# A layer of causal softmax attention, gated feed-forward and linear attention

A Trainium2 kernel in raw Bass, and a series of changes to it. Each change is traced through the code, then its result is given.

The kernel keeps `x` (2048 rows of 128) in SBUF and runs five hand-written engine streams that only semaphores order; `wave` staggers the stages over four chunks of 512 rows. Queries and keys are split into three BF16 parts, stored to DRAM and reloaded as rows of `kk` and `qq`, so that one matmul gives the score with its position bias and shift. For each chunk and each group of four heads, the tensor engine writes scores into PSUM banks 0 to 5, the scalar engine puts exponentials into three slots of `probs`, the vector engine masks them, and the tensor engine sums into bank 6. The vector engine copies bank 6 into `ot` and raises `ot_ready`; `turn_sums` then transposes `ot` into bank 7, and `normalize` divides into `att`. The gated feed-forward, the linear attention and a second pass of the feed-forward follow in the same wave style before `x` is stored.

## The inputs

The reference program's inputs, by name, type and shape:

~~~text
L0_attn_a_x: float32 [1, 2048, 128]
L0_attn_a_W_Q: float32 [128, 128]
L0_attn_a_W_K: float32 [128, 128]
L0_attn_a_W_V: float32 [128, 128]
L0_attn_a_W_O: float32 [128, 128]
L0_attn_b_w_qkv: float32 [384, 128]
L0_attn_b_w_out: float32 [128, 128]
L0_ffn_W_r: float32 [128, 128]
L0_ffn_W_k: float32 [128, 128]
L0_ffn_W_v: float32 [128, 128]
L0_ffn_mu_r: float32 [128]
L0_ffn_mu_k: float32 [128]
~~~

## The kernel

This version passes the check below.

~~~python
from contextlib import ExitStack
import numpy as np
import concourse.bass as bass
from concourse import mybir
F32 = mybir.dt.float32
BF16 = mybir.dt.bfloat16
I32 = mybir.dt.int32
ALU = mybir.AluOpType
ACT = mybir.ActivationFunctionType
AX = mybir.AxisListType
RMAX = bass.bass_isa.ReduceOp.max
P = 128
T = 2048
D = 128
H = 16
HD = D // H
TILES = T // P
CH = 512
NCH = T // CH
TPC = CH // P
G = H // 4
EPS = 1e-5
PARTS = 3
PAIR_ROWS = PARTS * PARTS * HD
POS_ROWS = 12
SHIFT_ROW = 96
ROWS = SHIFT_ROW + PARTS
CONST_ROWS = ROWS - PAIR_ROWS
SHIFT = 32.0
V1 = HD + 1
VPAD = 24
W_Q, W_K, W_V, W_O, W_R, W_KK, W_VV, W_QKV, W_OUT, MU_R, MU_K = (
    0, 128, 256, 384, 512, 640, 768, 896, 1280, 1408, 1409)
N_W = 1410
C_ID, C_TRI, C_BLK, C_HM, C_CQ, C_SQ, C_CK, C_SK = 0, 128, 256, 384, 400, 528, 656, 784
N_C = 912
def program(nc, x_in, w_in, c_in, cb_in, krow_in, qrow_in, out):
    with ExitStack() as ctx:
        def sb(name, shape, dt):
            return ctx.enter_context(nc.sbuf_tensor(name, shape, dt))
        def sem(name):
            return ctx.enter_context(nc.semaphore(name))
        ps = ctx.enter_context(nc.psum_tensor("ps", [P, 8, CH], F32))
        kk = sb("kk", [P, H * T], BF16)
        qq = sb("qq", [P, H * T], BF16)
        probs = sb("probs", [P, 3 * 4 * CH], F32)
        x = sb("x", [P, TILES, D], F32)
        vaug = sb("vaug", [P, TILES, H * V1 + VPAD], F32)
        vgrp_area = sb("vgrp_area", [P, 1280], F32)
        vgrp = vgrp_area[:, 0:TILES * (4 * V1 + VPAD)].rearrange("p (t v) -> p t v", t=TILES)
        ot = sb("ot", [P, G * CH], F32)
        att = sb("att", [P, TILES * D], F32)
        w = sb("w", [P, N_W], F32)
        cs = sb("cs", [P, N_C], F32)
        cb = sb("cb", [P, 2 * P], BF16)
        stats = sb("stats", [P, TPC, 6], F32)
        mv = sb("mv", [P, 2, TPC, 2], F32)
        veps = sb("veps", [P, 2, TPC], F32)
        rstd = sb("rstd", [P, 2, TPC], F32)
        neghalf = sb("neghalf", [P, TPC], F32)
        norms = sb("norms", [H, 2, NCH], F32)
        norm2 = sb("norm2", [H, 2], F32)
        bound = sb("bound", [H, 1], F32)
        bound_all = sb("bound_all", [H, 1], F32)
        flag = sb("flag", [1, 1], I32)
        warm = sb("warm", [P, 2], F32)
        negmax = sb("negmax", [P, H * TILES], F32)
        nmt = sb("nmt", [P, 2, 2, P], F32)
        nmp = sb("nmp", [P, 2, PARTS, P], BF16)
        omu = sb("omu", [P, 2], F32)
        rden = sb("rden", [P, 2, 64], F32)
        kvb = sb("kvb", [P, D + H], F32)
        ksum = sb("ksum", [P, 1], F32)
        xt_a = probs[:, 0:T]
        xh_a = probs[:, 2048:3072].rearrange("p (b n) -> p b n", b=2)
        qf = probs[:, 3072:4096].rearrange("p (b n) -> p b n", b=2)
        kf = probs[:, 4096:5120].rearrange("p (b n) -> p b n", b=2)
        res = probs[:, 5120:6144].rearrange("p (b n) -> p b n", b=2)
        sq = vgrp_area[:, 0:2 * CH].rearrange("p (b n) -> p b n", b=2)
        qparts = ot[:, :].bitcast(BF16)[:, 0:2 * PARTS * CH].rearrange("p (b j n) -> p b j n", b=2, j=PARTS)
        kparts = att[:, :].bitcast(BF16)[:, 0:2 * PARTS * CH].rearrange("p (b j n) -> p b j n", b=2, j=PARTS)
        kk32 = kk[:, :].bitcast(F32)
        qq32 = qq[:, :].bitcast(F32)
        area = [kk32[:, T * i:T * (i + 1)] for i in range(8)] + [qq32[:, T * i:T * (i + 1)] for i in range(5)]
        (att_t, xh, prev_r, prev_k, mix_r, mix_k, relu_k, kact, exp_r, one_r, xt_b, q_act, qft) = area
        k_rot, k_exp, k_relu, k_feat = exp_r, one_r, relu_k, kact
        q_rot, q_exp, q_relu, q_feat = prev_r, prev_k, mix_r, mix_k
        heads_out = mix_k
        rot_tmp = q_act
        xt_f = qq32[:, 5 * T:6 * T + 1]
        vb = qq32[:, 6 * T + 8:6 * T + 8 + TILES * (D + 1)].rearrange("p (t n) -> p t n", t=TILES)
        qs = nc.dram_tensor("qs", [PARTS, H, HD, T], BF16, kind="Internal").ap()
        ks = nc.dram_tensor("ks", [PARTS, H, HD, T], BF16, kind="Internal").ap()
        ms = nc.dram_tensor("ms", [2, P, PARTS, P], BF16, kind="Internal").ap()
        def sems(names):
            return [sem(s) for s in names.split()]
        x_loaded = [sem(f"x_loaded{n}") for n in range(NCH)]
        qk_loaded = [sem(f"qk_loaded{n}") for n in range(NCH)]
        w_loaded, c_loaded, rows_loaded, pieces_out, stored = sems("w_loaded c_loaded rows_loaded pieces_out stored")
        pool_ready, dve_step = sems("pool_ready dve_step")
        ln_var, ln_rstd, xh_ready, xt_psum, xt_ready = (
            [sem(f"{s}{i}") for i in range(4)] for s in ("ln_var", "ln_rstd", "xh_ready", "xt_psum", "xt_ready"))
        qkv_psum, qk_sbuf, hi_ready, res_ready, mid_ready, parts_ready, v_ready = sems(
            "qkv_psum qk_sbuf hi_ready res_ready mid_ready parts_ready v_ready")
        norm_psum, norm_ready, squares, bound_ready, all_max, flag_ready, g_scores, g_max, g_turned, g_parts, g_stored, g_rows, g_step = sems(
            "norm_psum norm_ready squares bound_ready all_max flag_ready g_scores g_max g_turned g_parts g_stored g_rows g_step")
        s_done, exp_done, mask_done, pv_done, v_staged, ot_ready, o_turned, o_norm = sems(
            "s_done exp_done mask_done pv_done v_staged ot_ready o_turned o_norm")
        att_psum, att_ready, y_psum, y_added = sems("att_psum att_ready y_psum y_added")
        shifted, mixed, fk_psum, fr_psum, relu_ready, exp_r_ready, one_ready, kact_ready, fv_psum, f_added = sems(
            "shifted mixed fk_psum fr_psum relu_ready exp_r_ready one_ready kact_ready fv_psum f_added")
        bqkv_psum, bv_ready, rot_ready, feat_act, feat_ready, qft_psum, qft_ready, kv_psum, kv_ready = sems(
            "bqkv_psum bv_ready rot_ready feat_act feat_ready qft_psum qft_ready kv_psum kv_ready")
        n_psum, n_ready, nt_psum, nt_ready, y2_psum, y2_added = sems("n_psum n_ready nt_psum nt_ready y2_psum y2_added")
        ident = cs[:, C_ID:C_ID + P]
        block = ctx.enter_context(nc.Block())
        def kbs(c):
            return TPC * (c + 1)
        def kbs_before(c):
            return sum(G * kbs(i) for i in range(c))
        def reuse(c, per_kb, slot):
            return min((per_kb * kbs(i) - 1 - slot) % 3 for i in (c, max(c - 1, 0)))
        def at_least(eng, s, count):
            if count > 0:
                eng.wait_ge(s, count)
        def cols(n):
            return slice(CH * n, CH * (n + 1))
        def tiles(n):
            return slice(TPC * n, TPC * (n + 1))
        def wave(stages):
            last = max(lag for lag, _ in stages)
            for s in range(NCH + last):
                for lag, stage in sorted(stages, key=lambda x: -x[0]):
                    if 0 <= s - lag < NCH:
                        stage(s - lag)
        LN1, LN2, LN3, LN4 = range(4)
        @block.sync
        def _(sp):
            xd = x_in.rearrange("(t p) d -> p t d", p=P)
            for n in range(NCH):
                sp.dma_start(x[:, tiles(n), :], xd[:, tiles(n), :]).then_inc(x_loaded[n], 16)
                if n == 0:
                    sp.dma_start(cs[:, :], c_in).then_inc(c_loaded, 16)
                    sp.dma_start(w[:, :], w_in).then_inc(w_loaded, 16)
            sp.dma_start(cb[:, :], cb_in.bitcast(BF16)).then_inc(rows_loaded, 16)
            sp.dma_start(kk[PAIR_ROWS:ROWS, :], krow_in.bitcast(BF16)).then_inc(rows_loaded, 16)
            sp.dma_start(qq[PAIR_ROWS:ROWS, :], qrow_in.bitcast(BF16)).then_inc(rows_loaded, 16)
            kk3 = kk[:, :].rearrange("p (h t) -> p h t", h=H)
            qq3 = qq[:, :].rearrange("p (h t) -> p h t", h=H)
            for n in range(NCH):
                sp.wait_ge(parts_ready, 2 * (n + 1))
                sp.dma_start(qs.rearrange("j h d t -> (h d) j t")[:, :, cols(n)], qparts[:, n % 2]).then_inc(pieces_out, 16)
                sp.dma_start(ks.rearrange("j h d t -> (h d) j t")[:, :, cols(n)], kparts[:, n % 2]).then_inc(pieces_out, 16)
                sp.wait_ge(pieces_out, 32 * (n + 1))
                for j in range(PARTS):
                    for i in range(PARTS):
                        r = HD * (PARTS * j + i)
                        sp.dma_start(qq3[r:r + HD, :, cols(n)],
                                     qs[j].rearrange("h d t -> d h t")[:, :, cols(n)]).then_inc(qk_loaded[n], 16)
                        sp.dma_start(kk3[r:r + HD, :, cols(n)],
                                     ks[i].rearrange("h d t -> d h t")[:, :, cols(n)]).then_inc(qk_loaded[n], 16)
            sp.wait_ge(flag_ready, 1)
            small = sp.value_load(flag[0:1, 0:1], min_val=0, max_val=1)
            with sp.If(small == 0):
                sp.wait_ge(g_parts, 2)
                sp.dma_start(ms.rearrange("a p j q -> p a (j q)"), nmp[:, :, :, :].rearrange("p a j q -> p a (j q)")).then_inc(g_stored, 16)
                sp.wait_ge(g_stored, 16)
                sp.dma_start(qq[SHIFT_ROW:ROWS, :].rearrange("j (r q) -> j r q", q=P), ms.rearrange("a p j q -> j (a p) q")).then_inc(g_rows, 16)
            od = out.rearrange("(t p) d -> p t d", p=P)
            for n in range(NCH):
                sp.wait_ge(f_added, NCH + n + 1)
                sp.dma_start(od[:, tiles(n), :], x[:, tiles(n), :]).then_inc(stored, 16)
            sp.wait_ge(stored, 16 * NCH)
        @block.gpsimd
        def _(pool):
            nc.gpsimd.memset(neghalf[:], -0.5).then_inc(pool_ready, 1)
            nc.gpsimd.memset(vaug[:], 1.0).then_inc(pool_ready, 1)
            pool.wait_ge(pool_ready, 1)
            def rstd_of(l, n):
                pool.wait_ge(ln_var[l], n + 1)
                nc.gpsimd.tensor_tensor(rstd[:, n % 2], veps[:, n % 2], neghalf[:], ALU.pow).then_inc(ln_rstd[l], 1)
            def middle_parts(n):
                for s, pt in ((0, qparts), (1, kparts)):
                    pool.wait_ge(res_ready, 2 * n + s + 1)
                    nc.gpsimd.tensor_copy(pt[:, n % 2, 1], res[:, s]).then_inc(mid_ready, 1)
            wave([(0, lambda n: rstd_of(LN1, n)), (2, middle_parts)])
            pool.wait_ge(bound_ready, 1)
            nc.gpsimd.partition_all_reduce(bound_all[:], bound[:], H, RMAX).then_inc(all_max, 1)
            def one_plus(f, n):
                pool.wait_ge(exp_r_ready, NCH * f + n + 1)
                nc.gpsimd.tensor_scalar(one_r[:, cols(n)], exp_r[:, cols(n)], 1.0, 1.0, ALU.mult, ALU.add).then_inc(one_ready, 1)
            wave([(1, lambda n: rstd_of(LN2, n)), (4, lambda n: one_plus(0, n)), (5, lambda n: rstd_of(LN3, n))])
            wave([(2, lambda n: rstd_of(LN4, n)), (5, lambda n: one_plus(1, n))])
        @block.scalar
        def _(act):
            act.wait_ge(pool_ready, 1)
            nc.scalar.activation(warm[:, 0:1], neghalf[:, 0:1], ACT.Exp).then_inc(exp_done, 3)
            def turned(psum, ready, n, bank, dst):
                act.wait_ge(psum, n + 1)
                nc.scalar.copy(dst, ps[:, bank, :]).then_inc(ready, 1)
            def take_qk(n):
                act.wait_ge(qkv_psum, n + 1)
                if n >= 2:
                    act.wait_ge(parts_ready, 2 * (n - 1))
                    act.wait_ge(pieces_out, 32 * (n - 1))
                nc.scalar.mul(qf[:, n % 2], ps[:, 4, :], float(HD) ** -0.5).then_inc(qk_sbuf, 1)
                nc.scalar.copy(kf[:, n % 2], ps[:, 5, :]).then_inc(qk_sbuf, 1)
                act.wait_ge(qk_sbuf, 2 * n + 2)
                nc.scalar.copy(qparts[:, n % 2, 0], qf[:, n % 2]).then_inc(hi_ready, 1)
                nc.scalar.copy(kparts[:, n % 2, 0], kf[:, n % 2]).then_inc(hi_ready, 1)
                for s, full in enumerate((qf, kf)):
                    at_least(act, norm_psum, n)
                    nc.scalar.square(sq[:, s], full[:, n % 2]).then_inc(squares, 1)
            wave([(1, lambda n: turned(xt_psum[LN1], xt_ready[LN1], n, 2 + n % 2, xt_a[:, cols(n)])), (2, take_qk)])
            def exps(c, g):
                k0 = g * kbs(c) + kbs_before(c)
                for kb in range(kbs(c)):
                    w0 = max(0, kb - TPC * c) * P
                    slot = probs[:, kb % 3 * 4 * CH:(kb % 3 + 1) * 4 * CH].rearrange("p (h q) -> p h q", h=4)
                    for u in range(2):
                        n = 2 * kb + u
                        if u == 0:
                            act.wait_ge(pv_done, k0 + (kb + 1 if kb >= 3 else 3 - reuse(c, 1, kb)))
                        act.wait_ge(s_done, k0 * 2 + n + 1)
                        nc.scalar.activation(slot[:, 2 * u:2 * u + 2, w0:CH], ps[:, 2 * (n % 3):2 * (n % 3) + 2, w0:CH],
                                             ACT.Exp).then_inc(exp_done, 1)
            for c in range(NCH):
                with act.Fori(0, G) as g:
                    exps(c, g)
            def shift(f, n):
                act.wait_ge(xt_ready[(LN2, LN4)[f]], n + 1)
                nc.scalar.activation(prev_r[:, cols(n)], xt_f[:, cols(n)], ACT.Copy, scale=omu[:, 0:1]).then_inc(shifted, 1)
                nc.scalar.activation(prev_k[:, cols(n)], xt_f[:, cols(n)], ACT.Copy, scale=omu[:, 1:2]).then_inc(shifted, 1)
            def gate(f, n, bank):
                act.wait_ge(fk_psum, NCH * f + n + 1)
                nc.scalar.activation(relu_k[:, cols(n)], ps[:, bank, :], ACT.Relu).then_inc(relu_ready, 1)
                act.wait_ge(fr_psum, NCH * f + n + 1)
                nc.scalar.activation(exp_r[:, cols(n)], ps[:, bank + 1, :], ACT.Exp, scale=-1.0).then_inc(exp_r_ready, 1)
            def take_v(n):
                act.wait_ge(bqkv_psum, n + 1)
                nc.scalar.copy(vb[:, tiles(n), 0:D], ps[:, 4, :].rearrange("p (t d) -> p t d", t=TPC)).then_inc(bv_ready, 1)
            def feature_parts(n):
                for s, (src, e, r) in enumerate(((q_rot, q_exp, q_relu), (k_rot, k_exp, k_relu))):
                    act.wait_ge(rot_ready, 2 * n + s + 1)
                    nc.scalar.activation(e[:, cols(n)], src[:, cols(n)], ACT.Exp).then_inc(feat_act, 1)
                    nc.scalar.activation(r[:, cols(n)], src[:, cols(n)], ACT.Relu).then_inc(feat_act, 1)
            wave([(0, lambda n: turned(att_psum, att_ready, n, 0, att_t[:, cols(n)])),
                  (2, lambda n: turned(xt_psum[LN2], xt_ready[LN2], n, 2, xt_f[:, 1 + CH * n:1 + CH * (n + 1)])),
                  (3, lambda n: shift(0, n)),
                  (4, lambda n: gate(0, n, 3)),
                  (6, lambda n: turned(xt_psum[LN3], xt_ready[LN3], n, 0, xt_b[:, cols(n)])),
                  (7, take_v),
                  (8, feature_parts),
                  (9, lambda n: turned(qft_psum, qft_ready, n, 2, qft[:, cols(n)]))])
            wave([(1, lambda n: turned(nt_psum, nt_ready, n, 2, att_t[:, cols(n)])),
                  (3, lambda n: turned(xt_psum[LN4], xt_ready[LN4], n, 4, xt_f[:, 1 + CH * n:1 + CH * (n + 1)])),
                  (4, lambda n: shift(1, n)),
                  (5, lambda n: gate(1, n, 5))])
        @block.vector
        def _(dve):
            steps = [0]
            def then(ins):
                steps[0] += 1
                ins.then_inc(dve_step, 1)
                dve.wait_ge(dve_step, steps[0])
            def ln_stats(l, n):
                for j in range(TPC):
                    ins = nc.vector.bn_stats(stats[:, j, :], x[:, TPC * n + j, :])
                then(ins)
                for j in range(TPC):
                    ins = nc.vector.bn_aggr(mv[:, n % 2, j, :], stats[:, j, :])
                then(ins)
                nc.vector.tensor_scalar(veps[:, n % 2], mv[:, n % 2, :, 1], EPS, None, ALU.add).then_inc(ln_var[l], 1)
            def ln_apply(l, n, dst):
                dve.wait_ge(ln_rstd[l], n + 1)
                for j in range(TPC):
                    ins = nc.vector.tensor_scalar(dst[:, P * j:P * (j + 1)], x[:, TPC * n + j, :], mv[:, n % 2, j, 0:1],
                                                  rstd[:, n % 2, j:j + 1], ALU.subtract, ALU.mult)
                ins.then_inc(xh_ready[l], 1)
            def ln1_stats(n):
                dve.wait_ge(x_loaded[n], 16)
                ln_stats(LN1, n)
            def ln1_apply(n):
                if n >= 2:
                    dve.wait_ge(xt_psum[LN1], n - 1)
                ln_apply(LN1, n, xh_a[:, n % 2])
            def split(n):
                dve.wait_ge(qkv_psum, n + 1)
                dve.wait_ge(pool_ready, 2)
                nc.vector.tensor_copy(
                    vaug[:, tiles(n), 0:H * V1].rearrange("p t (h v) -> p t h v", h=H)[:, :, :, 0:HD],
                    ps[:, 6, :].rearrange("p (t h v) -> p t h v", t=TPC, h=H)).then_inc(v_ready, 1)
                for s, (full, pt) in enumerate(((qf, qparts), (kf, kparts))):
                    dve.wait_ge(hi_ready, 2 * n + s + 1)
                    if n >= 1:
                        dve.wait_ge(parts_ready, 2 * n - 1 + s)
                        dve.wait_ge(mid_ready, 2 * n - 1 + s)
                    nc.vector.tensor_tensor(res[:, s], full[:, n % 2], pt[:, n % 2, 0], ALU.subtract).then_inc(res_ready, 1)
                for s, pt in enumerate((qparts, kparts)):
                    dve.wait_ge(mid_ready, 2 * n + s + 1)
                    nc.vector.tensor_tensor(pt[:, n % 2, 2], res[:, s], pt[:, n % 2, 1], ALU.subtract).then_inc(parts_ready, 1)
            def norm_max(n):
                dve.wait_ge(norm_psum, n + 1)
                nc.vector.tensor_reduce(norms[:, :, n:n + 1], ps[0:H, 0:2, :], AX.X, ALU.max).then_inc(norm_ready, 1)
            dve.wait_ge(w_loaded, 16)
            nc.vector.tensor_scalar(omu[:, :], w[:, MU_R:MU_K + 1], -1.0, 1.0, ALU.mult, ALU.add)
            wave([(0, ln1_stats), (1, ln1_apply), (2, split), (3, norm_max)])
            dve.wait_ge(norm_ready, NCH)
            then(nc.vector.tensor_reduce(norm2[:, :], norms[:, :, :], AX.X, ALU.max))
            nc.vector.tensor_tensor(bound[:, :], norm2[:, 0:1], norm2[:, 1:2], ALU.mult).then_inc(bound_ready, 1)
            dve.wait_ge(all_max, 1)
            nc.vector.tensor_scalar(flag[0:1, 0:1], bound_all[0:1, 0:1], SHIFT ** 2, None, ALU.is_le).then_inc(flag_ready, 1)
            dve.wait_ge(flag_ready, 1)
            small = dve.value_load(flag[0:1, 0:1], min_val=0, max_val=1)
            with dve.If(small == 0):
                nc.vector.memset(warm[:, 1:2], 0.0).then_inc(g_max, 2)
                for qb in range(TILES):
                    with dve.Fori(0, H // 2) as hp:
                        for i in range(2):
                            dve.wait_ge(g_scores, hp * 2 + (H * qb + i + 1))
                            nq = -(-(qb + 1) * P // CH)
                            nc.vector.tensor_reduce(negmax[:, bass.ds(hp * (2 * TILES) + (i * TILES + qb), 1)],
                                                    ps[:, 4 * i:4 * i + 4, :].rearrange("p b n -> p (b n)")[:, 0:(qb + 1) * P],
                                                    AX.X, ALU.max, negate=True).then_inc(g_max, 1)
                for a in range(2):
                    dve.wait_ge(g_turned, a + 1)
                    n1, n2, n3 = (nmp[:, a, j, :] for j in range(PARTS))
                    full, rest = nmt[:, a, 0, :], nmt[:, a, 1, :]
                    nc.vector.tensor_copy(full, ps[:, a, 0:P]).then_inc(g_step, 1)
                    dve.wait_ge(g_step, 4 * a + 1)
                    nc.vector.tensor_copy(n1, full).then_inc(g_step, 1)
                    dve.wait_ge(g_step, 4 * a + 2)
                    nc.vector.tensor_tensor(rest, full, n1, ALU.subtract).then_inc(g_step, 1)
                    dve.wait_ge(g_step, 4 * a + 3)
                    nc.vector.tensor_copy(n2, rest).then_inc(g_step, 1)
                    dve.wait_ge(g_step, 4 * a + 4)
                    nc.vector.tensor_tensor(n3, rest, n2, ALU.subtract).then_inc(g_parts, 1)
            def group(c, g):
                k0 = g * kbs(c) + kbs_before(c)
                dve.wait_ge(pv_done, k0 + 3)
                src = vaug[:, 0:kbs(c), bass.ds(g * (4 * V1), 4 * V1)]
                nc.vector.tensor_copy(vgrp[:, 0:kbs(c), 0:4 * V1], src).then_inc(v_staged, 1)
                for j in range(TPC):
                    kb = TPC * c + j
                    slot = probs[:, kb % 3 * 4 * CH:(kb % 3 + 1) * 4 * CH].rearrange("p (h q) -> p h q", h=4)[:, :, P * j:P * (j + 1)]
                    dve.wait_ge(exp_done, k0 * 2 + (3 + 2 * (kb + 1)))
                    nc.vector.tensor_tensor(slot, slot, cs[:, C_TRI:C_TRI + P].unsqueeze(1).broadcast_to([P, 4, P]),
                                            ALU.min).then_inc(mask_done, 1)
                dve.wait_ge(pv_done, k0 + (3 + kbs(c)))
                nc.vector.tensor_copy(ot[:, bass.ds(g * CH, CH)], ps[:, 6, :]).then_inc(ot_ready, 1)
            def normalize(c):
                for j in range(TPC):
                    t = TPC * c + j
                    dve.wait_ge(o_turned, t + 1)
                    if t >= 2:
                        dve.wait_ge(o_norm, t - 1)
                    sums = ps[:, 7, :].rearrange("p (h r) -> p h r", h=H)
                    inv = rden[:, j % 2, 0:H]
                    then(nc.vector.reciprocal(inv, sums[:, :, HD]))
                    nc.vector.tensor_tensor(att[:, D * t:D * (t + 1)].rearrange("p (h v) -> p h v", h=H), sums[:, :, 0:HD],
                                            inv.unsqueeze(2).broadcast_to([P, H, HD]), ALU.mult).then_inc(o_norm, 1)
            dve.wait_ge(v_ready, NCH)
            dve.wait_ge(norm_psum, NCH)
            nc.vector.memset(vgrp, 0.0).then_inc(ot_ready, 1)
            dve.wait_ge(ot_ready, 1)
            for c in range(NCH):
                if c:
                    dve.wait_ge(o_turned, TPC * c)
                with dve.Fori(0, G) as g:
                    group(c, g)
                normalize(c)
            nc.vector.memset(vb[:, :, D:D + 1], 1.0)
            nc.vector.memset(xt_f[:, 0:1], 0.0)
            def add_y(n):
                dve.wait_ge(y_psum, n + 1)
                nc.vector.tensor_tensor(x[:, tiles(n), :], ps[:, 1, :].rearrange("p (t d) -> p t d", t=TPC), x[:, tiles(n), :],
                                        ALU.add).then_inc(y_added, 1)
                dve.wait_ge(y_added, n + 1)
                ln_stats(LN2, n)
            def mix(f, n):
                for i, (prev, mixed_t) in enumerate(((prev_r, mix_r), (prev_k, mix_k))):
                    dve.wait_ge(shifted, 2 * (NCH * f + n) + i + 1)
                    nc.vector.scalar_tensor_tensor(mixed_t[:, cols(n)], xt_f[:, 1 + CH * n:1 + CH * (n + 1)],
                                                   w[:, MU_R + i:MU_R + i + 1], prev[:, cols(n)],
                                                   ALU.mult, ALU.add).then_inc(mixed, 1)
            def k_squared(f, n, bank):
                dve.wait_ge(relu_ready, NCH * f + n + 1)
                nc.vector.scalar_tensor_tensor(kact[:, cols(n)], ps[:, bank, :], 0.0, relu_k[:, cols(n)],
                                               ALU.max, ALU.mult).then_inc(kact_ready, 1)
            def add_mix(f, n, bank, l):
                dve.wait_ge(one_ready, NCH * f + n + 1)
                then(nc.vector.reciprocal(exp_r[:, cols(n)], one_r[:, cols(n)]))
                dve.wait_ge(fv_psum, NCH * f + n + 1)
                then(nc.vector.tensor_tensor(exp_r[:, cols(n)], ps[:, bank, :], exp_r[:, cols(n)], ALU.mult))
                nc.vector.tensor_tensor(x[:, tiles(n), :], x[:, tiles(n), :], exp_r[:, cols(n)].rearrange("p (t d) -> p t d", t=TPC),
                                        ALU.add).then_inc(f_added, 1)
                if l is not None:
                    dve.wait_ge(f_added, NCH * f + n + 1)
                    ln_stats(l, n)
            def rope(n):
                dve.wait_ge(bqkv_psum, n + 1)
                for bank, rot, c_cos, c_sin in ((5, q_rot, C_CQ, C_SQ), (7, k_rot, C_CK, C_SK)):
                    a = ps[:, bank, :].rearrange("p (t h e) -> p t h e", t=TPC, h=H)
                    cos, sin = (cs[:, c0 + HD * TPC * n:c0 + HD * TPC * (n + 1)].rearrange("p (t e) -> p t e", t=TPC).unsqueeze(2)
                                for c0 in (c_cos, c_sin))
                    r, tmp = (z[:, cols(n)].rearrange("p (t h e) -> p t h e", t=TPC, h=H) for z in (rot, rot_tmp))
                    e = HD // 2
                    nc.vector.tensor_tensor(r, a, cos.broadcast_to([P, TPC, H, HD]), ALU.mult)
                    nc.vector.tensor_tensor(tmp[:, :, :, 0:e], a[:, :, :, e:], sin[:, :, :, 0:e].broadcast_to([P, TPC, H, e]), ALU.mult)
                    then(nc.vector.tensor_tensor(tmp[:, :, :, e:], a[:, :, :, 0:e], sin[:, :, :, e:].broadcast_to([P, TPC, H, e]), ALU.mult))
                    nc.vector.tensor_tensor(rot[:, cols(n)], rot[:, cols(n)], rot_tmp[:, cols(n)], ALU.add).then_inc(rot_ready, 1)
                    dve.wait_ge(rot_ready, 2 * n + (1 if bank == 5 else 2))
            def features(n):
                for s, (e, r, feat) in enumerate(((q_exp, q_relu, q_feat), (k_exp, k_relu, k_feat))):
                    dve.wait_ge(feat_act, 4 * n + 2 * s + 2)
                    nc.vector.scalar_tensor_tensor(feat[:, cols(n)], e[:, cols(n)], 1.0, r[:, cols(n)],
                                                   ALU.min, ALU.add).then_inc(feat_ready, 1)
            wave([(1, add_y),
                  (2, lambda n: ln_apply(LN2, n, xh[:, cols(n)])),
                  (3, lambda n: mix(0, n)),
                  (4, lambda n: k_squared(0, n, 3)),
                  (5, lambda n: add_mix(0, n, 1, LN3)),
                  (6, lambda n: ln_apply(LN3, n, xh[:, cols(n)])),
                  (7, rope),
                  (8, features)])
            dve.wait_ge(kv_psum, 1)
            nc.vector.tensor_tensor(kvb[:, 0:D], ps[:, 6, 0:D], cs[:, C_BLK:C_BLK + D], ALU.mult)
            nc.vector.tensor_scalar(kvb[:, D:D + H], cs[:, C_HM:C_HM + H], ps[:, 6, D:D + 1], None, ALU.mult).then_inc(kv_ready, 1)
            def divide(n):
                dve.wait_ge(n_psum, n + 1)
                inv = rden[:, n % 2, :]
                then(nc.vector.tensor_scalar(inv, ps[:, 1, 0:TPC * H], 1e-6, None, ALU.max))
                then(nc.vector.reciprocal(inv, inv))
                nc.vector.tensor_tensor(heads_out[:, cols(n)].rearrange("p (h v) -> p h v", v=HD),
                                        ps[:, 0, :].rearrange("p (h v) -> p h v", v=HD),
                                        inv.unsqueeze(2).broadcast_to([P, TPC * H, HD]), ALU.mult).then_inc(n_ready, 1)
            def add_y2(n):
                dve.wait_ge(y2_psum, n + 1)
                nc.vector.tensor_tensor(x[:, tiles(n), :], ps[:, 3, :].rearrange("p (t d) -> p t d", t=TPC), x[:, tiles(n), :],
                                        ALU.add).then_inc(y2_added, 1)
                dve.wait_ge(y2_added, n + 1)
                ln_stats(LN4, n)
            wave([(0, divide),
                  (2, add_y2),
                  (3, lambda n: ln_apply(LN4, n, xh[:, cols(n)])),
                  (4, lambda n: mix(1, n)),
                  (5, lambda n: k_squared(1, n, 5)),
                  (6, lambda n: add_mix(1, n, 7, None))])
        @block.tensor
        def _(pe):
            def turn(src, bank, done):
                for j in range(TPC):
                    ins = nc.tensor.transpose(ps[:, bank, P * j:P * (j + 1)], src[:, P * j:P * (j + 1)], ident)
                ins.then_inc(done, 1)
            def natural(bank, src, c0):
                for j in range(TPC):
                    ins = nc.tensor.matmul(ps[:, bank, P * j:P * (j + 1)], src[:, P * j:P * (j + 1)], w[:, c0:c0 + D],
                                           start=True, stop=True)
                return ins
            def turn_ln1(n):
                pe.wait_ge(xh_ready[LN1], n + 1)
                at_least(pe, xt_ready[LN1], n - 1)
                turn(xh_a[:, n % 2], 2 + n % 2, xt_psum[LN1])
            def qkv(n):
                pe.wait_ge(xt_ready[LN1], n + 1)
                if n:
                    pe.wait_ge(qk_sbuf, 2 * n)
                    pe.wait_ge(v_ready, n)
                src = xt_a[:, cols(n)]
                nc.tensor.matmul(ps[:, 4, :], w[:, W_Q:W_Q + D], src, start=True, stop=True)
                nc.tensor.matmul(ps[:, 5, :], w[:, W_K:W_K + D], src, start=True, stop=True)
                natural(6, src, W_V).then_inc(qkv_psum, 1)
            pe.wait_ge(c_loaded, 16)
            nc.tensor.transpose(ps[:, 7, 0:P], ident, ident).then_inc(pv_done, 3)
            pe.wait_ge(w_loaded, 16)
            def square_norms(n):
                pe.wait_ge(squares, 2 * n + 2)
                at_least(pe, norm_ready, n)
                for s in range(2):
                    ins = nc.tensor.matmul(ps[0:H, s, :], cs[:, C_HM:C_HM + H], sq[:, s], start=True, stop=True)
                ins.then_inc(norm_psum, 1)
            wave([(1, turn_ln1), (2, qkv), (3, square_norms)])
            for n in range(NCH):
                pe.wait_ge(qk_loaded[n], 16 * 2 * PARTS * PARTS)
            pe.wait_ge(rows_loaded, 48)
            pe.wait_ge(flag_ready, 1)
            small = pe.value_load(flag[0:1, 0:1], min_val=0, max_val=1)
            with pe.If(small == 0):
                pe.wait_ge(v_ready, NCH)
                pe.wait_ge(qk_sbuf, 2 * NCH)
                pe.wait_ge(norm_ready, NCH)
                for qb in range(TILES):
                    with pe.Fori(0, H // 2) as hp:
                        for i in range(2):
                            head = hp * (2 * T) + i * T
                            pe.wait_ge(g_max, hp * 2 + (H * qb + i + 1))
                            for k0 in range(0, (qb + 1) * P, CH):
                                k1 = min(k0 + CH, (qb + 1) * P)
                                bank = 4 * i + k0 // CH
                                ins = nc.tensor.matmul(ps[:, bank, 0:k1 - k0], qq[0:SHIFT_ROW, bass.ds(head + qb * P, P)],
                                                       kk[0:SHIFT_ROW, bass.ds(head + k0, k1 - k0)],
                                                       start=True, stop=True)
                            ins = nc.tensor.matmul(ps[:, bank, k1 - k0 - P:k1 - k0], cb[:, 0:P], cb[:, P:2 * P],
                                                   start=False, stop=True, skip_group_check=True)
                            ins.then_inc(g_scores, 1)
                pe.wait_ge(g_max, H * TILES + 2)
                for a in range(2):
                    nc.tensor.transpose(ps[:, a, 0:P], negmax[:, P * a:P * (a + 1)], ident).then_inc(g_turned, 1)
                pe.wait_ge(g_parts, 2)
                pe.wait_ge(g_rows, 16)
            def score(c, g, n):
                kb, u = n // 2, n % 2
                w0 = max(0, kb - TPC * c) * P
                k0 = g * kbs(c) + kbs_before(c)
                b = n % 3
                pe.wait_ge(exp_done, k0 * 2 + (n + 1 if n >= 3 else 3 - reuse(c, 2, n)))
                for i in range(2):
                    head = g * (4 * T) + (2 * u + i) * T
                    ins = nc.tensor.matmul(ps[:, 2 * b + i, w0:CH], kk[0:ROWS, bass.ds(head + kb * P, P)],
                                           qq[0:ROWS, bass.ds(head + (c * CH + w0), CH - w0)], start=True, stop=True)
                ins.then_inc(s_done, 1)
            def weigh(c, g, kb):
                j = kb - TPC * c
                w0 = max(0, j) * P
                k0 = g * kbs(c) + kbs_before(c)
                if kb == 0:
                    pe.wait_ge(v_staged, g + (G * c + 1))
                    pe.wait_ge(ot_ready, g + (G * c + 1))
                pe.wait_ge(exp_done, k0 * 2 + (3 + 2 * (kb + 1)))
                if j >= 0:
                    pe.wait_ge(mask_done, g * TPC + (G * TPC * c + j + 1))
                slot = probs[:, kb % 3 * 4 * CH:(kb % 3 + 1) * 4 * CH].rearrange("p (h q) -> p h q", h=4)
                for i in range(4):
                    ins = nc.tensor.matmul(ps[32 * i:32 * i + 32, 6, w0:CH], vgrp[:, kb, V1 * i:V1 * i + 32], slot[:, i, w0:CH],
                                           start=(kb == 0), stop=(j >= 0), skip_group_check=True)
                ins.then_inc(pv_done, 1)
            def group(c, g, nxt):
                for kb in range(1, kbs(c)):
                    score(c, g, 2 * kb)
                    score(c, g, 2 * kb + 1)
                    weigh(c, g, kb - 1)
                if nxt is not None:
                    score(*nxt, 0)
                    score(*nxt, 1)
                weigh(c, g, kbs(c) - 1)
            def turn_sums(c):
                pe.wait_ge(ot_ready, G * (c + 1) + 1)
                for j in range(TPC):
                    t = TPC * c + j
                    at_least(pe, o_norm, t)
                    for g in range(G):
                        ins = nc.tensor.transpose(ps[:, 7, P * g:P * (g + 1)], ot[:, g * CH + j * P:g * CH + (j + 1) * P], ident)
                    ins.then_inc(o_turned, 1)
            pe.wait_ge(v_ready, NCH)
            pe.wait_ge(norm_ready, NCH)
            pe.wait_ge(qk_sbuf, 2 * NCH)
            score(0, 0, 0)
            score(0, 0, 1)
            for c in range(NCH):
                with pe.Fori(0, G - 1) as g:
                    group(c, g, (c, g + 1))
                group(c, G - 1, (c + 1, 0) if c + 1 < NCH else None)
                turn_sums(c)
            def turn_att(n):
                pe.wait_ge(o_norm, TPC * (n + 1))
                at_least(pe, att_ready, n)
                turn(att[:, cols(n)], 0, att_psum)
            def project(n):
                pe.wait_ge(att_ready, n + 1)
                at_least(pe, y_added, n)
                natural(1, att_t[:, cols(n)], W_O).then_inc(y_psum, 1)
            def turn_xh(l, n, bank):
                pe.wait_ge(xh_ready[l], n + 1)
                at_least(pe, xt_ready[l], n)
                turn(xh[:, cols(n)], bank, xt_psum[l])
            def mix_in(f, n, bank):
                pe.wait_ge(mixed, 2 * (NCH * f + n) + 2)
                at_least(pe, kact_ready, NCH * f + n)
                nc.tensor.matmul(ps[:, bank, :], w[:, W_KK:W_KK + D], mix_k[:, cols(n)], start=True, stop=True).then_inc(fk_psum, 1)
                at_least(pe, exp_r_ready, NCH * f + n)
                natural(bank + 1, mix_r[:, cols(n)], W_R).then_inc(fr_psum, 1)
            def mix_out(f, n, bank):
                pe.wait_ge(kact_ready, NCH * f + n + 1)
                at_least(pe, f_added, NCH * f + n)
                natural(bank, kact[:, cols(n)], W_VV).then_inc(fv_psum, 1)
            def mix_in_1(n):
                at_least(pe, bv_ready, n - 2)
                mix_in(0, n, 3)
            def mix_out_1(n):
                pe.wait_ge(y_added, NCH)
                mix_out(0, n, 1)
            def turn_b(n):
                pe.wait_ge(att_ready, NCH)
                turn_xh(LN3, n, 0)
            def qkv_b(n):
                pe.wait_ge(xt_ready[LN3], n + 1)
                at_least(pe, rot_ready, 2 * n)
                pe.wait_ge(exp_r_ready, min(NCH, n + 3))
                at_least(pe, bv_ready, n)
                for i, bank in enumerate((5, 7, 4)):
                    ins = natural(bank, xt_b[:, cols(n)], W_QKV + D * i)
                ins.then_inc(bqkv_psum, 1)
            def summarize(n):
                pe.wait_ge(feat_ready, 2 * n + 1)
                pe.wait_ge(xt_ready[LN2], NCH)
                at_least(pe, qft_ready, n)
                turn(q_feat[:, cols(n)], 2, qft_psum)
                pe.wait_ge(feat_ready, 2 * n + 2)
                pe.wait_ge(bv_ready, n + 1)
                for j in range(TPC):
                    t = TPC * n + j
                    ins = nc.tensor.matmul(ps[:, 6, 0:D + 1], k_feat[:, P * t:P * (t + 1)], vb[:, t, :],
                                           start=(t == 0), stop=(t == TILES - 1))
                if n == NCH - 1:
                    ins.then_inc(kv_psum, 1)
            wave([(0, turn_att), (1, project), (2, lambda n: turn_xh(LN2, n, 2)), (4, mix_in_1), (5, mix_out_1),
                  (6, turn_b), (7, qkv_b), (9, summarize)])
            def numerators(n):
                pe.wait_ge(kv_ready, 1)
                pe.wait_ge(qft_ready, n + 1)
                at_least(pe, n_ready, n)
                for j in range(TPC):
                    t = TPC * n + j
                    q = qft[:, P * t:P * (t + 1)]
                    nc.tensor.matmul(ps[:, 0, P * j:P * (j + 1)], q, kvb[:, 0:D], start=True, stop=True)
                    ins = nc.tensor.matmul(ps[:, 1, H * j:H * (j + 1)], q, kvb[:, D:D + H], start=True, stop=True)
                ins.then_inc(n_psum, 1)
            def turn_heads(n):
                pe.wait_ge(n_ready, n + 1)
                pe.wait_ge(qft_ready, NCH)
                at_least(pe, nt_ready, n)
                turn(heads_out[:, cols(n)], 2, nt_psum)
            def project_b(n):
                pe.wait_ge(nt_ready, n + 1)
                at_least(pe, y2_added, n)
                natural(3, att_t[:, cols(n)], W_OUT).then_inc(y2_psum, 1)
            wave([(0, numerators), (1, turn_heads), (2, project_b), (3, lambda n: turn_xh(LN4, n, 4)),
                  (5, lambda n: mix_in(1, n, 5)), (6, lambda n: mix_out(1, n, 7))])
def constants():
    f = np.float32
    def high(a):
        return (np.ascontiguousarray(a, f).view(np.uint32) & np.uint32(0xFFFF0000)).view(f)
    def bits(a):
        return (np.ascontiguousarray(a, f).view(np.uint32) >> np.uint32(16)).astype(np.uint16)
    c = np.zeros((P, N_C), f)
    c[:, C_ID:C_ID + P] = np.eye(P)
    k, q = np.arange(P)[:, None], np.arange(P)[None, :]
    c[:, C_TRI:C_TRI + P] = np.where(k <= q, f(3e38), f(0))
    c[:, C_BLK:C_BLK + P] = k // HD == q // HD
    c[:, C_HM:C_HM + H] = k // HD == np.arange(H)[None, :]
    inv = (1.0 / f(10000.0) ** (np.arange(0, HD, 2, dtype=f) / f(HD))).astype(f)
    ang = np.arange(T, dtype=f)[:, None] * inv[None, :]
    cos, sin = np.cos(ang), np.sin(ang)
    cos, sin = np.concatenate([cos, cos], 1), np.concatenate([-sin, sin], 1)
    for base, tab, s in ((C_CQ, cos, HD ** -0.5), (C_SQ, sin, HD ** -0.5), (C_CK, cos, 1.0), (C_SK, sin, 1.0)):
        c[:, base:base + TILES * HD] = (tab * f(s)).reshape(TILES, P, HD).transpose(1, 0, 2).reshape(P, -1)
    cb = np.zeros((P, 2 * P), f)
    cb[:, 0:P] = np.eye(P)
    cb[:, P:] = np.where(q > k, -1e30, 0.0)
    slopes = (f(1.0) / f(256.0) ** ((np.arange(H, dtype=f) + f(1)) / f(H))).astype(f)
    parts, rest = [], slopes
    for _ in range(PARTS):
        part = high(rest)
        parts.append(part)
        rest = rest - part
    pos = np.arange(T)
    hi, lo = pos // P * P, pos % P
    krows, qrows = np.zeros((CONST_ROWS, H, T), f), np.zeros((CONST_ROWS, H, T), f)
    for j, part in enumerate(parts):
        r = 4 * j
        krows[r], qrows[r] = hi[None, :], part[:, None]
        krows[r + 1], qrows[r + 1] = part[:, None], -hi[None, :]
        krows[r + 2], qrows[r + 2] = lo[None, :], part[:, None]
        krows[r + 3], qrows[r + 3] = part[:, None], -lo[None, :]
    krows[SHIFT_ROW - PAIR_ROWS:] = 1.0
    qrows[SHIFT_ROW - PAIR_ROWS] = -SHIFT
    return c, bits(cb), bits(krows.reshape(CONST_ROWS, H * T)), bits(qrows.reshape(CONST_ROWS, H * T))
def kernel(L0_attn_a_x, L0_attn_a_W_Q, L0_attn_a_W_K, L0_attn_a_W_V, L0_attn_a_W_O, L0_attn_b_w_qkv, L0_attn_b_w_out,
           L0_ffn_W_r, L0_ffn_W_k, L0_ffn_W_v, L0_ffn_mu_r, L0_ffn_mu_k):
    import concourse.bacc as bacc
    from concourse.bass_utils import run_bass_kernel_spmd
    nc = bacc.Bacc("TRN2", target_bir_lowering=False, num_devices=1)
    weights = np.concatenate(
        [np.asarray(m).T for m in (L0_attn_a_W_Q, L0_attn_a_W_K, L0_attn_a_W_V, L0_attn_a_W_O, L0_ffn_W_r, L0_ffn_W_k,
                                   L0_ffn_W_v, L0_attn_b_w_qkv, L0_attn_b_w_out)]
        + [np.asarray(L0_ffn_mu_r)[:, None], np.asarray(L0_ffn_mu_k)[:, None]], axis=1)
    consts, consts_b, krows, qrows = constants()
    arrays = {
        "in_x": np.ascontiguousarray(np.asarray(L0_attn_a_x).reshape(T, D)),
        "in_weights": np.ascontiguousarray(weights),
        "in_consts": consts, "in_consts_b": consts_b, "in_krows": krows, "in_qrows": qrows,
    }
    args = [nc.dram_tensor(name, a.shape, mybir.dt.from_np(a.dtype), kind="ExternalInput").ap() for name, a in arrays.items()]
    out = nc.dram_tensor("out_y", (T, D), F32, kind="ExternalOutput").ap()
    program(nc, *args, out)
    r = run_bass_kernel_spmd(nc, [arrays], core_ids=[0])
    return r.results[0]["out_y"].reshape(1, T, D)
~~~

## The check

Each version is built for the chip and then run in the instruction-level simulator with its race detector on. The run must end, and the outputs must be finite and agree with the reference within bounds. A version can fail by a data race (a PSUM bank conflict among them), a semaphore race, a deadlock, NaN or inf, wrong values, a read of memory that it has not written, or a refusal by the build. The simulator fills memory that was never written with NaN and refuses most reads of bytes that still belong to an earlier tile.

## Change 1, to the kernel above

~~~diff
--- before.py
+++ after.py
@@ -142,9 +142,9 @@
                 if n == 0:
                     sp.dma_start(cs[:, :], c_in).then_inc(c_loaded, 16)
                     sp.dma_start(w[:, :], w_in).then_inc(w_loaded, 16)
-            sp.dma_start(cb[:, :], cb_in.bitcast(BF16)).then_inc(rows_loaded, 16)
-            sp.dma_start(kk[PAIR_ROWS:ROWS, :], krow_in.bitcast(BF16)).then_inc(rows_loaded, 16)
-            sp.dma_start(qq[PAIR_ROWS:ROWS, :], qrow_in.bitcast(BF16)).then_inc(rows_loaded, 16)
+            sp.dma_start(cb[:, :], cb_in).then_inc(rows_loaded, 16)
+            sp.dma_start(kk[PAIR_ROWS:ROWS, :], krow_in).then_inc(rows_loaded, 16)
+            sp.dma_start(qq[PAIR_ROWS:ROWS, :], qrow_in).then_inc(rows_loaded, 16)
             kk3 = kk[:, :].rearrange("p (h t) -> p h t", h=H)
             qq3 = qq[:, :].rearrange("p (h t) -> p h t", h=H)
             for n in range(NCH):
@@ -525,7 +525,8 @@
                 k0 = g * kbs(c) + kbs_before(c)
                 if kb == 0:
                     pe.wait_ge(v_staged, g + (G * c + 1))
-                    pe.wait_ge(ot_ready, g + (G * c + 1))
+                    if c or not isinstance(g, int):
+                        pe.wait_ge(ot_ready, g + G * c)
                 pe.wait_ge(exp_done, k0 * 2 + (3 + 2 * (kb + 1)))
                 if j >= 0:
                     pe.wait_ge(mask_done, g * TPC + (G * TPC * c + j + 1))
@@ -544,7 +545,7 @@
                     score(*nxt, 1)
                 weigh(c, g, kbs(c) - 1)
             def turn_sums(c):
-                pe.wait_ge(ot_ready, G * (c + 1) + 1)
+                pe.wait_ge(ot_ready, G * (c + 1))
                 for j in range(TPC):
                     t = TPC * c + j
                     at_least(pe, o_norm, t)
@@ -637,11 +638,9 @@
             wave([(0, numerators), (1, turn_heads), (2, project_b), (3, lambda n: turn_xh(LN4, n, 4)),
                   (5, lambda n: mix_in(1, n, 5)), (6, lambda n: mix_out(1, n, 7))])
 def constants():
+    import ml_dtypes
+    bf = ml_dtypes.bfloat16
     f = np.float32
-    def high(a):
-        return (np.ascontiguousarray(a, f).view(np.uint32) & np.uint32(0xFFFF0000)).view(f)
-    def bits(a):
-        return (np.ascontiguousarray(a, f).view(np.uint32) >> np.uint32(16)).astype(np.uint16)
     c = np.zeros((P, N_C), f)
     c[:, C_ID:C_ID + P] = np.eye(P)
     k, q = np.arange(P)[:, None], np.arange(P)[None, :]
@@ -654,18 +653,18 @@
     cos, sin = np.concatenate([cos, cos], 1), np.concatenate([-sin, sin], 1)
     for base, tab, s in ((C_CQ, cos, HD ** -0.5), (C_SQ, sin, HD ** -0.5), (C_CK, cos, 1.0), (C_SK, sin, 1.0)):
         c[:, base:base + TILES * HD] = (tab * f(s)).reshape(TILES, P, HD).transpose(1, 0, 2).reshape(P, -1)
-    cb = np.zeros((P, 2 * P), f)
+    cb = np.zeros((P, 2 * P), bf)
     cb[:, 0:P] = np.eye(P)
     cb[:, P:] = np.where(q > k, -1e30, 0.0)
     slopes = (f(1.0) / f(256.0) ** ((np.arange(H, dtype=f) + f(1)) / f(H))).astype(f)
     parts, rest = [], slopes
     for _ in range(PARTS):
-        part = high(rest)
+        part = rest.astype(bf).astype(f)
         parts.append(part)
         rest = rest - part
     pos = np.arange(T)
     hi, lo = pos // P * P, pos % P
-    krows, qrows = np.zeros((CONST_ROWS, H, T), f), np.zeros((CONST_ROWS, H, T), f)
+    krows, qrows = np.zeros((CONST_ROWS, H, T), bf), np.zeros((CONST_ROWS, H, T), bf)
     for j, part in enumerate(parts):
         r = 4 * j
         krows[r], qrows[r] = hi[None, :], part[:, None]
@@ -674,7 +673,7 @@
         krows[r + 3], qrows[r + 3] = part[:, None], -lo[None, :]
     krows[SHIFT_ROW - PAIR_ROWS:] = 1.0
     qrows[SHIFT_ROW - PAIR_ROWS] = -SHIFT
-    return c, bits(cb), bits(krows.reshape(CONST_ROWS, H * T)), bits(qrows.reshape(CONST_ROWS, H * T))
+    return c, cb, krows.reshape(CONST_ROWS, H * T), qrows.reshape(CONST_ROWS, H * T)
 def kernel(L0_attn_a_x, L0_attn_a_W_Q, L0_attn_a_W_K, L0_attn_a_W_V, L0_attn_a_W_O, L0_attn_b_w_qkv, L0_attn_b_w_out,
            L0_ffn_W_r, L0_ffn_W_k, L0_ffn_W_v, L0_ffn_mu_r, L0_ffn_mu_k):
     import concourse.bacc as bacc
~~~

The change builds the constant arrays as bfloat16 on the host, drops the bitcasts on their loads, and lowers or skips the tensor engine's waits on `ot_ready` in `weigh` and `turn_sums`. Two things are to be checked: whether each constant array reaches `cb`, `kk` and `qq` in the tile's own dtype, and whether every lowered `ot_ready` count is reached only after the `ot` copy it stands for.

`constants()` makes `cb`, `krows` and `qrows` with dtype `bf`, and `mybir.dt.from_np(a.dtype)` declares the inputs from them. The destinations are BF16 too, 128 x 256 for `cb` and 27 x 32768 for the row slices of `kk` and `qq`, so each load is a plain copy.

`ot_ready` is raised once by `nc.vector.memset(vgrp, 0.0).then_inc(ot_ready, 1)` and once per group by the copy of bank 6 into `ot`. In `weigh`, `g + G * c` now leaves out the newest earlier copy, but `v_staged` covers it: the group's `vgrp` copy stands behind that copy on the vector engine, whose queue is strict FIFO.

`turn_sums(0)` waits for 4, which the memset and groups 0, 1 and 2 supply before group 3 is weighed. The last `weigh` brings `pv_done` to 19. That releases the vector engine's write of `ot[:, 1536:2048]`, while the tensor engine goes straight on to its fourth transpose, which reads `ot[:, 1536:1664]`. No semaphore orders that read against that write, so they race on `ot`.

Verdict: it fails with a data race.

Result: the version failed with a data race.

~~~text
RaceCondition: Single-core race (core 0)
WRITE(ot) without proper synchronization with prior op READ(ot) which is PE instruction #185, but this WRITE is only synchronized with PE instructions through #181.
Prior Instruction I-3676 :  PE Matmult out=[dt.float32@ps_set+3968:[[4096, 128], [1, 128]]] in=[dt.float32@cs_set:[[912, 128], [1, 128]], dt.float32@ot_set+1536:[[2048, 128], [1, 128]]] start_tensor_calc=True stop_tensor_calc=True is_transpose=True tile_size=(128, 128) tile_position=(0, 0)  update:S[o_turned]++1
Current Instruction I-1636 : DVE TensorCopy out=[dt.float32@ot_set:R[DVE_tmp_1641][[2048, 128], [1, 512]]] in=[dt.float32@ps_set+3072:[[4096, 128], [1, 512]]]  update:S[ot_ready]++1
~~~

## Change 2, to the kernel above

~~~diff
--- before.py
+++ after.py
@@ -544,7 +544,7 @@
                     score(*nxt, 1)
                 weigh(c, g, kbs(c) - 1)
             def turn_sums(c):
-                pe.wait_ge(ot_ready, G * (c + 1) + 1)
+                pe.wait_ge(ot_ready, G * (c + 1))
                 for j in range(TPC):
                     t = TPC * c + j
                     at_least(pe, o_norm, t)
~~~

The change lowers the count of `ot_ready` that `turn_sums` waits for from `G * (c + 1) + 1` to `G * (c + 1)`. Two things are to be checked: whether that count is reached only after the last group of chunk `c` has been copied into `ot`, and whether the `ot_ready` wait in `weigh` counts the same increments, the one on the `vgrp` memset included.

Two kinds of instruction raise `ot_ready`: the memset in `nc.vector.memset(vgrp, 0.0).then_inc(ot_ready, 1)`, and in each group the copy of bank 6 into `ot[:, bass.ds(g * CH, CH)]`. After group g of chunk c the count is G * c + g + 2. `turn_sums(0)` now waits for 4, which is the memset and the copies of groups 0, 1 and 2; the copy of group 3 makes it 5.

`weigh` counts the same increments. For group 3 of chunk 0 its wait `g + (G * c + 1)` is also 4, so the tensor engine has already seen that value before it weighs the group, and the wait in `turn_sums` holds nothing back.

The last `weigh` of group 3 raises `pv_done` to 19. The vector engine, waiting for 12 + 3 + 4 = 19, then writes `ot[:, 1536:2048]`. The tensor engine meanwhile issues four transposes for j = 0, and the one with g = 3 reads `ot[:, 1536:1664]`. Neither waits for the other, so bank 7 can receive columns the copy has not filled: a data race on `ot`.

Verdict: it fails with a data race.

Result: the version failed with a data race.

~~~text
RaceCondition: Single-core race (core 0)
WRITE(ot) without proper synchronization with prior op READ(ot) which is PE instruction #185, but this WRITE is only synchronized with PE instructions through #181.
Prior Instruction I-3677 :  PE Matmult out=[dt.float32@ps_set+3968:[[4096, 128], [1, 128]]] in=[dt.float32@cs_set:[[912, 128], [1, 128]], dt.float32@ot_set+1536:[[2048, 128], [1, 128]]] start_tensor_calc=True stop_tensor_calc=True is_transpose=True tile_size=(128, 128) tile_position=(0, 0)  update:S[o_turned]++1
Current Instruction I-1636 : DVE TensorCopy out=[dt.float32@ot_set:R[DVE_tmp_1641][[2048, 128], [1, 512]]] in=[dt.float32@ps_set+3072:[[4096, 128], [1, 512]]]  update:S[ot_ready]++1
~~~

## Change 3, to the kernel above

~~~diff
--- before.py
+++ after.py
@@ -142,9 +142,9 @@
                 if n == 0:
                     sp.dma_start(cs[:, :], c_in).then_inc(c_loaded, 16)
                     sp.dma_start(w[:, :], w_in).then_inc(w_loaded, 16)
-            sp.dma_start(cb[:, :], cb_in.bitcast(BF16)).then_inc(rows_loaded, 16)
-            sp.dma_start(kk[PAIR_ROWS:ROWS, :], krow_in.bitcast(BF16)).then_inc(rows_loaded, 16)
-            sp.dma_start(qq[PAIR_ROWS:ROWS, :], qrow_in.bitcast(BF16)).then_inc(rows_loaded, 16)
+            sp.dma_start(cb[:, :], cb_in).then_inc(rows_loaded, 16)
+            sp.dma_start(kk[PAIR_ROWS:ROWS, :], krow_in).then_inc(rows_loaded, 16)
+            sp.dma_start(qq[PAIR_ROWS:ROWS, :], qrow_in).then_inc(rows_loaded, 16)
             kk3 = kk[:, :].rearrange("p (h t) -> p h t", h=H)
             qq3 = qq[:, :].rearrange("p (h t) -> p h t", h=H)
             for n in range(NCH):
~~~

The change removes `.bitcast(BF16)` from the three loads of `cb_in`, `krow_in` and `qrow_in`, and leaves the host arrays as they were. Two things are to be checked: whether the dtype that `bits` gives these arrays is the dtype of `cb`, `kk` and `qq`, and whether a DMA issued from `sp` may carry the source and destination dtypes that result.

`bits` shifts the float32 words right by 16 and ends in `.astype(np.uint16)`, so the arrays `in_consts_b`, `in_krows` and `in_qrows` are uint16, and `mybir.dt.from_np(a.dtype)` declares the DRAM tensors with that dtype. `cb`, `kk` and `qq` are made by `sb` with BF16. The shapes agree, 128 x 256 and 27 x 32768, and both types have two bytes, but the dtypes differ: uint16 on the source side, BF16 on the destination side.

All three loads are issued from `sp`. The Trainium skill's page "DMA: Bandwidth & Descriptors" defines a cast during DMA as a source dtype that differs from the destination dtype, allows it only from GpSimd, and says this is enforced at build time. Equal widths do not exempt a load.

The stream of `sp` reaches `sp.dma_start(cb[:, :], cb_in)` first of the three, so the build stops there. A cast would also be wrong in value: the pattern of 1.0 is 0x3F80, which as an integer is 16256. That fault is never met, because no program is built.

Verdict: the build refuses it.

Result: the version was refused by the build.

~~~text
ValueError: only gpsimd can initiate dmas that cast (dtypes that differ, or float32r to float32r), but attempted to cast in_=AP(tensor=DRamTensorHandle(name='in_consts_b', shape=VecI64([128, 256]), dtype=dt.uint16, base_partition=0, manual_sbuf_range=None, manual_base_name=None, donated_from=None), offset=0, ap=[[256, 128], [1, 256]], const_val=None, runtime_checks=(), dep_tracking_offset=None) to out=AP(tensor=SBTensorHandle(name='cb', shape=VecI64([128, 256]), dtype=dt.bfloat16, base_partition=0, manual_sbuf_range=None, manual_base_name=None, donated_from=None), offset=0, ap=[[256, 128], [1, 256]], const_val=None, runtime_checks=(), dep_tracking_offset=None)
  line 695, in kernel: program(nc, *args, out)
  line 137, in program: @block.sync
  line 145, in _: sp.dma_start(cb[:, :], cb_in).then_inc(rows_loaded, 16)
~~~

## Change 4, to the kernel above

~~~diff
--- before.py
+++ after.py
@@ -142,9 +142,9 @@
                 if n == 0:
                     sp.dma_start(cs[:, :], c_in).then_inc(c_loaded, 16)
                     sp.dma_start(w[:, :], w_in).then_inc(w_loaded, 16)
-            sp.dma_start(cb[:, :], cb_in.bitcast(BF16)).then_inc(rows_loaded, 16)
-            sp.dma_start(kk[PAIR_ROWS:ROWS, :], krow_in.bitcast(BF16)).then_inc(rows_loaded, 16)
-            sp.dma_start(qq[PAIR_ROWS:ROWS, :], qrow_in.bitcast(BF16)).then_inc(rows_loaded, 16)
+            sp.dma_start(cb[:, :], cb_in).then_inc(rows_loaded, 16)
+            sp.dma_start(kk[PAIR_ROWS:ROWS, :], krow_in).then_inc(rows_loaded, 16)
+            sp.dma_start(qq[PAIR_ROWS:ROWS, :], qrow_in).then_inc(rows_loaded, 16)
             kk3 = kk[:, :].rearrange("p (h t) -> p h t", h=H)
             qq3 = qq[:, :].rearrange("p (h t) -> p h t", h=H)
             for n in range(NCH):
@@ -361,8 +361,7 @@
                                             inv.unsqueeze(2).broadcast_to([P, H, HD]), ALU.mult).then_inc(o_norm, 1)
             dve.wait_ge(v_ready, NCH)
             dve.wait_ge(norm_psum, NCH)
-            nc.vector.memset(vgrp, 0.0).then_inc(ot_ready, 1)
-            dve.wait_ge(ot_ready, 1)
+            then(nc.vector.memset(vgrp, 0.0))
             for c in range(NCH):
                 if c:
                     dve.wait_ge(o_turned, TPC * c)
@@ -525,7 +524,8 @@
                 k0 = g * kbs(c) + kbs_before(c)
                 if kb == 0:
                     pe.wait_ge(v_staged, g + (G * c + 1))
-                    pe.wait_ge(ot_ready, g + (G * c + 1))
+                    if c or not isinstance(g, int):
+                        pe.wait_ge(ot_ready, g + G * c)
                 pe.wait_ge(exp_done, k0 * 2 + (3 + 2 * (kb + 1)))
                 if j >= 0:
                     pe.wait_ge(mask_done, g * TPC + (G * TPC * c + j + 1))
@@ -544,7 +544,7 @@
                     score(*nxt, 1)
                 weigh(c, g, kbs(c) - 1)
             def turn_sums(c):
-                pe.wait_ge(ot_ready, G * (c + 1) + 1)
+                pe.wait_ge(ot_ready, G * (c + 1))
                 for j in range(TPC):
                     t = TPC * c + j
                     at_least(pe, o_norm, t)
@@ -637,11 +637,9 @@
             wave([(0, numerators), (1, turn_heads), (2, project_b), (3, lambda n: turn_xh(LN4, n, 4)),
                   (5, lambda n: mix_in(1, n, 5)), (6, lambda n: mix_out(1, n, 7))])
 def constants():
+    import ml_dtypes
+    bf = ml_dtypes.bfloat16
     f = np.float32
-    def high(a):
-        return (np.ascontiguousarray(a, f).view(np.uint32) & np.uint32(0xFFFF0000)).view(f)
-    def bits(a):
-        return (np.ascontiguousarray(a, f).view(np.uint32) >> np.uint32(16)).astype(np.uint16)
     c = np.zeros((P, N_C), f)
     c[:, C_ID:C_ID + P] = np.eye(P)
     k, q = np.arange(P)[:, None], np.arange(P)[None, :]
@@ -654,18 +652,18 @@
     cos, sin = np.concatenate([cos, cos], 1), np.concatenate([-sin, sin], 1)
     for base, tab, s in ((C_CQ, cos, HD ** -0.5), (C_SQ, sin, HD ** -0.5), (C_CK, cos, 1.0), (C_SK, sin, 1.0)):
         c[:, base:base + TILES * HD] = (tab * f(s)).reshape(TILES, P, HD).transpose(1, 0, 2).reshape(P, -1)
-    cb = np.zeros((P, 2 * P), f)
+    cb = np.zeros((P, 2 * P), bf)
     cb[:, 0:P] = np.eye(P)
     cb[:, P:] = np.where(q > k, -1e30, 0.0)
     slopes = (f(1.0) / f(256.0) ** ((np.arange(H, dtype=f) + f(1)) / f(H))).astype(f)
     parts, rest = [], slopes
     for _ in range(PARTS):
-        part = high(rest)
+        part = rest.astype(bf).astype(f)
         parts.append(part)
         rest = rest - part
     pos = np.arange(T)
     hi, lo = pos // P * P, pos % P
-    krows, qrows = np.zeros((CONST_ROWS, H, T), f), np.zeros((CONST_ROWS, H, T), f)
+    krows, qrows = np.zeros((CONST_ROWS, H, T), bf), np.zeros((CONST_ROWS, H, T), bf)
     for j, part in enumerate(parts):
         r = 4 * j
         krows[r], qrows[r] = hi[None, :], part[:, None]
@@ -674,7 +672,7 @@
         krows[r + 3], qrows[r + 3] = part[:, None], -lo[None, :]
     krows[SHIFT_ROW - PAIR_ROWS:] = 1.0
     qrows[SHIFT_ROW - PAIR_ROWS] = -SHIFT
-    return c, bits(cb), bits(krows.reshape(CONST_ROWS, H * T)), bits(qrows.reshape(CONST_ROWS, H * T))
+    return c, cb, krows.reshape(CONST_ROWS, H * T), qrows.reshape(CONST_ROWS, H * T)
 def kernel(L0_attn_a_x, L0_attn_a_W_Q, L0_attn_a_W_K, L0_attn_a_W_V, L0_attn_a_W_O, L0_attn_b_w_qkv, L0_attn_b_w_out,
            L0_ffn_W_r, L0_ffn_W_k, L0_ffn_W_v, L0_ffn_mu_r, L0_ffn_mu_k):
     import concourse.bacc as bacc
~~~

The change makes the host constants bfloat16 and loads them without bitcasts, moves the `vgrp` memset from `ot_ready` to `dve_step`, and lowers or skips the `ot_ready` waits in `weigh` and `turn_sums`. Two things are to be checked: whether each remaining `ot_ready` count matches its `ot` copy, and whether the first group of chunk 0 and its last, which that wait does not hold back, are ordered by `v_staged`.

`then(nc.vector.memset(vgrp, 0.0))` raises `dve_step` and waits for it, so only the copy of bank 6 in `group` raises `ot_ready`. When every group before (c, g) has been copied, the count is G * c + g, exactly what `weigh` waits for before its `start=(kb == 0)` matmuls overwrite bank 6. `turn_sums` waits for 4, 8, 12 and 16, each the copy of group 3 of its chunk.

In chunk 0, group 0 has the count 0, and group 3 has the int `G - 1` and no wait. Group 0 needs `v_staged` at 1, which follows the awaited memset, and `v_ready` at 4 has already freed bank 6. Group 3 needs `v_staged` at 4, raised by a `vgrp` copy queued behind the `ot` copy of group 2. The Trainium skill's page "PSUM — Partial Sum Buffer" gives VectorE a strict FIFO queue and completion-time updates, so bank 6 has been read.

The constant arrays have dtype `bf` and their destinations are BF16, so the loads from `sp` are plain copies. The values of `hi` and `lo` are exact in BF16, and `rest - part` carries each rounding error of a slope into its next part, so the position bias holds.

Verdict: it passes the check.

Result: the version passed the check.
